# A change to a kernel

A Trainium2 kernel in Tile. Each change is traced through the code before it is run; then its result is given, and at the end why.

## The inputs

From the reference program:

~~~python
kernel_name = 'mk_decoder_preln_d2_seqx_r8_9a8519'
~~~

The reference program's inputs, by name, type and shape:

~~~text
x: float32 [16, 256, 128]
ctx_1024: float32 [16, 64, 128]
L0_attn_Wq: float32 [128, 1024]
L0_attn_Wk: float32 [128, 1024]
L0_attn_Wv: float32 [128, 1024]
L0_attn_Wo: float32 [1024, 128]
L0_attn_bo: float32 [128]
L0_xattn_W_lin: float32 [256, 128]
L0_xattn_b_lin: float32 [128]
L0_xattn_W_gate: float32 [256, 128]
L0_xattn_b_gate: float32 [128]
L0_ffn_ln_gamma: float32 [128]
L0_ffn_ln_beta: float32 [128]
L0_ffn_router_w: float32 [128, 8]
L0_ffn_gate_up_w: float32 [8, 128, 1024]
L0_ffn_down_w: float32 [8, 512, 128]
L0_ffn_shared_gate_up_w: float32 [128, 256]
L0_ffn_shared_down_w: float32 [128, 128]
L1_attn_qkv_w: float32 [384, 128]
L1_attn_qkv_b: float32 [384]
L1_attn_out_w: float32 [128, 128]
L1_attn_out_b: float32 [128]
L1_xattn_w_q: float32 [128, 128]
L1_xattn_w_kv: float32 [256, 128]
L1_xattn_w_out: float32 [128, 128]
L1_xattn_b_out: float32 [128]
L1_ffn_gate_w: float32 [128, 8]
L1_ffn_wg: float32 [8, 128, 64]
L1_ffn_wu: float32 [8, 128, 64]
L1_ffn_wd: float32 [8, 64, 128]
L1_ffn_sg: float32 [128, 128]
L1_ffn_su: float32 [128, 128]
L1_ffn_sd: float32 [128, 128]
~~~

## The kernel

This version passes the check below. Parts that the changes do not touch are left out, as marked.

~~~python
import math
from contextlib import ExitStack
import concourse.bass as bass
import concourse.tile as tile
from concourse import mybir
from concourse.masks import make_identity
from concourse._compat import with_exitstack
F32 = mybir.dt.float32
I32 = mybir.dt.int32
AF = mybir.ActivationFunctionType
ALU = mybir.AluOpType
AX = mybir.AxisListType
PSUM = bass.MemoryType.PSUM
P = 128
B, N, D = 16, 256, 128
S = 64
T = B * N
CH = 512
NCHUNK = T // CH
TPC = CH // P
H = 16
E = 8
LN_EPS = 1e-5
BIG = 1e30
def pipelined(units, stages, lags, background=()):
# ... lines 26 to 28 left out
        for stage, lag in zip(stages, lags):
# ... lines 30 to 33 left out
    for piece in background:
        piece()
@with_exitstack
def kernel_body(ctx: ExitStack, tc: tile.TileContext, a: dict, out: bass.AP):
    nc = tc.nc
    const = ctx.enter_context(tc.tile_pool(name="const", bufs=1))
    resid = ctx.enter_context(tc.tile_pool(name="resid", bufs=1))
    work = ctx.enter_context(tc.tile_pool(name="work", bufs=2))
    small = ctx.enter_context(tc.tile_pool(name="small", bufs=4))
    def load(pool, shape, src, tag, queue=None):
# ... lines 44 to 58 left out
    ident = const.tile([P, P], F32, tag="ident", name="ident")
# ... lines 60 to 62 left out
    nhalf = const.tile([P, TPC], F32, tag="nhalf", name="nhalf")
# ... lines 64 to 67 left out
        st = small.tile([P, TPC, 6], F32, tag="ln_st", name=f"st_{tag}")
        mv = small.tile([P, TPC, 2], F32, tag="ln_mv", name=f"mv_{tag}")
# ... lines 70 to 73 left out
        ve = small.tile([P, TPC], F32, tag="ln_ve", name=f"ve_{tag}")
        nc.gpsimd.tensor_scalar(ve, mv[:, :, 1], LN_EPS, None, ALU.add)
        rstd = small.tile([P, TPC], F32, tag="ln_rstd", name=f"rstd_{tag}")
        nc.gpsimd.tensor_tensor(rstd, ve, nhalf, ALU.pow)
        return mv, rstd
    def normalise(dst, src, tag):
        mv, rstd = layernorm_stats(src, tag)
# ... lines 81 to 85 left out
    def transposed(psum_pool, ptag, src, tag):
        ps = psum_pool.tile([P, CH], F32, tag=ptag, name=f"tp_{tag}")
        for t in range(TPC):
            nc.tensor.transpose(ps[:, t * P : (t + 1) * P], src[:, t, :], ident)
        return ps
    def normed_T(dst, psum_pool, ptag, c, tag, xn=None):
        if xn is None:
            xn = work.tile([P, TPC, D], F32, tag="xn", name=f"xn_{tag}")
        normalise(xn, x[c], tag)
        nc.scalar.copy(dst, transposed(psum_pool, ptag, xn, tag))
    with ExitStack() as ph:
        DH = 64
        NPAIR = H // 2
        wpool = ph.enter_context(tc.tile_pool(name="w_a0", bufs=1))
# ... lines 100 to 107 left out
        strip = wpool.tile([P, H, 2 * P], F32, tag="strip", name="strip0")
# ... lines 109 to 122 left out
        xtp = ph.enter_context(tc.tile_pool(name="xt_a0", bufs=2))
        qkvp = ph.enter_context(tc.tile_pool(name="qkv_a0", bufs=2))
        pp = ph.enter_context(tc.tile_pool(name="p_a0", bufs=10))
        ps_s = ph.enter_context(tc.tile_pool(name="ps_s0", bufs=4, space=PSUM))
        ps_m = ph.enter_context(tc.tile_pool(name="ps_m0", bufs=3, space=PSUM))
        ps_o = ph.enter_context(tc.tile_pool(name="ps_o0", bufs=1, space=PSUM))
        NQ = H // 4
        xnT, qkv, oT, probs, probsT = {}, {}, {}, {}, {}
        def prep(c):
            xnT[c] = xtp.tile([P, CH], F32, tag="xnT", name=f"xnT0_{c}")
            normed_T(xnT[c], ps_m, "m", c, f"a0_{c}")
            nc.gpsimd.tensor_tensor(
                x[c], x[c], bob.unsqueeze(1).to_broadcast([P, TPC, D]), ALU.add
            )
        def qk_piece(b, pair, which):
            if b not in qkv:
                qkv[b] = (
                    qkvp.tile([P, NPAIR, N], F32, tag="q", name=f"q0_{b}"),
                    qkvp.tile([P, NPAIR, N], F32, tag="k", name=f"k0_{b}"),
                    qkvp.tile([P, 2, H * DH], F32, tag="v", name=f"v0_{b}"),
                )
            lo = (b % 2) * N
            w = (wq, wk)[which]
            ps = ps_m.tile([P, 2, N], F32, tag="m", name=f"pqk0_{b}_{pair}")
            for u in range(2):
                nc.tensor.matmul(
                    ps[:, u, :], w[:, (pair + u) * P : (pair + u + 1) * P],
                    xnT[b // 2][:, lo : lo + N], start=True, stop=True,
                )
            dst = qkv[b][which][:, pair : pair + 2, :]
            if which == 0:
                nc.scalar.activation(dst, ps, AF.Copy, scale=-(DH**-0.5))
            elif pair % 4 == 0:
                nc.scalar.copy(dst, ps)
            else:
                nc.vector.tensor_copy(dst, ps)
        def v_piece(b, jt, half):
            lo = (b % 2) * N
            ps = ps_m.tile([P, 512], F32, tag="m", name=f"pv0_{b}_{jt}_{half}")
            cols = slice(half * 512, half * 512 + 512)
            nc.tensor.matmul(
                ps, xnT[b // 2][:, lo + jt * P : lo + (jt + 1) * P], wv[:, cols],
                start=True, stop=True,
            )
            if jt == 0:
                nc.scalar.copy(qkv[b][2][:, jt, cols], ps)
            else:
                nc.vector.tensor_copy(qkv[b][2][:, jt, cols], ps)
        def scores(u):
            b, qd = u
            q, k, _ = qkv[b]
            heads = range(4 * qd, 4 * qd + 4)
            ps = {h: ps_s.tile([P, 3 * P], F32, tag="s", name=f"s0_{b}_{h}") for h in heads}
            for pair in (2 * qd, 2 * qd + 1):
                for cols, iq, nk in (
                    (slice(0, P), slice(0, P), P), (slice(P, 3 * P), slice(P, N), N)
                ):
                    for h in (2 * pair, 2 * pair + 1):
                        rows = slice((h % 2) * DH, (h % 2 + 1) * DH)
                        nc.tensor.matmul(
                            ps[h][:, cols], q[rows, pair, iq], k[rows, pair, 0:nk],
                            start=True, stop=True,
                        )
            for h in heads:
                softmax(b, h, ps[h])
        def softmax(b, h, ps):
            pr = pp.tile([P, 3 * P], F32, tag="pr", name=f"p0_{b}_{h}")
            nm = small.tile([P, 2], F32, tag="nm0", name=f"nm0_{b}_{h}", bufs=10)
# ... lines 191 to 201 left out
            for it, cols, _ in parts:
                nc.scalar.activation(
                    pr[:, cols], pr[:, cols], AF.Exp, bias=nm[:, it : it + 1], scale=-1.0,
                    accum_out=sm[:, it : it + 1],
# ... lines 206 to 212 left out
        def flip(u):
            b, qd = u
            for h in range(4 * qd, 4 * qd + 4):
                pr = probs.pop((b, h))
                ps = ps_m.tile([P, 3 * P], F32, tag="m", name=f"t0_{b}_{h}")
                for blk in range(3):
                    cols = slice(blk * P, (blk + 1) * P)
                    nc.tensor.transpose(ps[:, cols], pr[:, cols], ident)
                pT = pp.tile([P, 3 * P], F32, tag="pT", name=f"pT0_{b}_{h}")
                nc.vector.tensor_copy(pT, ps)
                probsT[b, h] = pT
        def values(u):
            b, qd = u
            v = qkv[b][2]
            if qd == 0:
                oT[b] = qkvp.tile([P, NPAIR, N], F32, tag="oT", name=f"oT0_{b}")
            po = ps_o.tile([P, 2, N], F32, tag="o", name=f"o0_{b}_{qd}")
            for i in range(2):
                pair = 2 * qd + i
                for jt, c0 in ((0, 0), (1, P)):
                    for h in (2 * pair, 2 * pair + 1):
                        rows = slice((h % 2) * DH, (h % 2 + 1) * DH)
                        pT = probsT[b, h]
                        nc.tensor.matmul(
                            po[rows, i, c0:N], v[:, jt, h * DH : (h + 1) * DH],
                            pT[:, 0:N] if jt == 0 else pT[:, N:],
                            start=(jt == 0), stop=(jt == 1),
                        )
            for h in range(4 * qd, 4 * qd + 4):
                del probsT[b, h]
            nc.scalar.copy(oT[b][:, 2 * qd : 2 * qd + 2, :], po)
        def project_out(b):
# ... lines 245 to 251 left out
            xs = x[b // 2][:, (b % 2) * 2 : (b % 2) * 2 + 2, :]
            nc.vector.tensor_tensor(xs, xs, ps, ALU.add)
        with tc.manual_schedule(engines={mybir.EngineType.PE}):
# ... lines 255 to 264 left out
            units = [(b, qd) for b in range(B) for qd in range(NQ)]
            for i in range(len(units) + 2):
                b, qd = divmod(i, NQ)
                nxt = b + 1
                first, second = [], []
# ... lines 270 to 288 left out
    wpool = ctx.enter_context(tc.tile_pool(name="w_rest", bufs=1))
# ... lines 290 to 321 left out
    wo1 = wpool.tile([P, D], F32, tag="wo1", name="wo1")
    for s4 in range(4):
        for g in range(4):
            at, h = (s4 * 4 + g) * 8, 4 * g + (g + s4) % 4
# ... lines 326 to 358 left out
    with ExitStack() as ph:
        hold = ph.enter_context(tc.tile_pool(name="hold_x0", bufs=1))
# ... lines 361 to 372 left out
        xn, xnT, wcT = {}, {}, {}
        def prep(c):
            xn[c] = hold.tile([P, TPC, D], F32, tag=f"xn{c}", name=f"xnx0_{c}")
            xnT[c] = hold.tile([P, CH], F32, tag=f"xnT{c}", name=f"xnTx0_{c}")
            wcT[c] = hold.tile([P, CH], F32, tag=f"wcT{c}", name=f"wcT_{c}")
            normed_T(xnT[c], ps_t, "t", c, f"x0_{c}", xn[c])
        def attend(c):
# ... lines 380 to 401 left out
            for k in range(2):
                rows = slice(k * S, (k + 1) * S)
# ... lines 404 to 415 left out
        def gate(c):
            ht = wk2.tile([P, TPC, D], F32, tag="ht", name=f"ht_{c}")
            gt = wk2.tile([P, TPC, D], F32, tag="gt", name=f"gt_{c}")
            for th in range(TPC // 2):
# ... lines 420 to 427 left out
                ts2 = slice(th * 2, th * 2 + 2)
# ... lines 429 to 431 left out
            nc.gpsimd.tensor_tensor(df, xn[c], ht, ALU.subtract)
            nc.gpsimd.tensor_tensor(df, df, gt, ALU.mult)
            nc.vector.tensor_tensor(ht, ht, df, ALU.add)
            nc.vector.tensor_tensor(x[c], x[c], ht, ALU.add)
        prep(0)
        for c in range(NCHUNK):
            if c + 1 < NCHUNK:
                prep(c + 1)
            attend(c)
        for c in range(NCHUNK):
            gate(c)
    def route(lg, tag):
        def bc(t):
            return t.unsqueeze(2).to_broadcast([P, TPC, E])
        def new(what, shape=(P, TPC, E)):
            return small.tile(list(shape), F32, tag=f"r_{what}", name=f"{what}_{tag}", bufs=2)
        def first_max(src, k):
            m = new(f"m{k}", (P, TPC))
            nc.vector.tensor_reduce(m, src, AX.X, ALU.max)
            eq = new(f"eq{k}")
            nc.vector.tensor_tensor(eq, src, bc(m), ALU.is_equal)
            nc.vector.tensor_tensor(eq, eq, rev, ALU.mult)
# ... lines 454 to 459 left out
        nc.vector.scalar_tensor_tensor(rest, oh1, -BIG, lg, ALU.mult, ALU.add)
        m2, oh2 = first_max(rest, 2)
        dm = new("dm", (P, TPC))
        nc.vector.tensor_tensor(dm, m2, m1, ALU.subtract)
        e2 = new("e2", (P, TPC))
        nc.scalar.activation(e2, dm, AF.Exp)
        w1 = new("w1", (P, TPC))
        nc.vector.tensor_scalar(w1, e2, 1.0, None, ALU.add)
        nc.vector.reciprocal(w1, w1)
        w2 = new("w2", (P, TPC))
        nc.vector.tensor_tensor(w2, e2, w1, ALU.mult)
        nc.vector.tensor_tensor(oh1, oh1, bc(w1), ALU.mult)
        nc.vector.tensor_tensor(oh2, oh2, bc(w2), ALU.mult)
        comb = new("comb")
        nc.vector.tensor_tensor(comb, oh1, oh2, ALU.add)
        return comb
    def logits_of(psum_pool, ptag, srcT, rw, tag):
# ... lines 477 to 481 left out
        lg = small.tile([P, TPC, E], F32, tag="r_lg", name=f"lgs_{tag}", bufs=2)
        nc.vector.tensor_copy(lg, pl)
        return lg
    def weights_T(dst, psum_pool, ptag, comb, tag):
        pc = psum_pool.tile([E, CH], F32, tag=ptag, name=f"cT_{tag}")
        for t in range(TPC):
            nc.tensor.matmul(
                pc[:, t * P : (t + 1) * P], comb[:, t, :], ident, start=True, stop=True
            )
        nc.vector.tensor_copy(dst, pc)
    with ExitStack() as ph:
        xtp = ph.enter_context(tc.tile_pool(name="xt_f0", bufs=2))
# ... lines 494 to 496 left out
        ps_m = ph.enter_context(tc.tile_pool(name="ps_mf0", bufs=2, space=PSUM))
        ps_y = ph.enter_context(tc.tile_pool(name="ps_yf0", bufs=2, space=PSUM))
        xT, cT, mid = {}, {}, {}
        def prep1(c):
            xn = work.tile([P, TPC, D], F32, tag="xn", name=f"xnf0_{c}")
            normalise(xn, x[c], f"f0a_{c}")
            xn2 = work.tile([P, TPC, D], F32, tag="xn2", name=f"xn2f0_{c}")
            normalise(xn2, xn, f"f0b_{c}")
            mid[c] = xn2
        def prep2(c):
            xT[c] = xtp.tile([P, CH], F32, tag="xT", name=f"xTf0_{c}")
            ps = transposed(ps_m, "m", mid.pop(c), f"f0_{c}")
            nc.vector.tensor_scalar(xT[c], ps, gam, bet, ALU.mult, ALU.add)
        def prep3(c):
            mid[c] = route(logits_of(ps_m, "m", xT[c], rw0, f"f0_{c}"), f"f0_{c}")
        def prep4(c):
            cT[c] = xtp.tile([E, CH], F32, tag="cT", name=f"cTf0_{c}")
            weights_T(cT[c], ps_m, "m", mid.pop(c), f"f0_{c}")
        def experts(c):
            py = ps_y.tile([P, CH], F32, tag="y", name=f"yf0_{c}")
            pending = []
            state = {}
            def down(last):
                w, hh, first = pending.pop(0)
                nc.tensor.matmul(py, w, hh, start=first, stop=last)
            def piece(n, e, f):
                if e == E:
                    wg, wu, wd, xe = sgu0[:, 0:P], sgu0[:, P:], sdn0, xT[c]
                else:
                    if f == 0:
                        pc = ps_m.tile([P, CH], F32, tag="m", name=f"cb0_{c}_{e}")
                        nc.tensor.matmul(pc, sel0[:, e, :], cT[c], start=True, stop=True)
                        state["xe"] = wk3.tile([P, CH], F32, tag="xe", name=f"xe_{c}_{e}")
                        nc.vector.tensor_tensor(state["xe"], xT[c], pc, ALU.mult)
                    xe = state["xe"]
                    wg = gu0[:, e, f * P : (f + 1) * P]
                    wu = gu0[:, e, F0 + f * P : F0 + (f + 1) * P]
                    wd = dn0[:, e * NF0 + f, :]
                pg = ps_g.tile([P, CH], F32, tag="g", name=f"g0_{c}_{n}")
                pu = ps_u.tile([P, CH], F32, tag="u", name=f"u0_{c}_{n}")
                nc.tensor.matmul(pg, wg, xT[c], start=True, stop=True)
                nc.tensor.matmul(pu, wu, xe, start=True, stop=True)
                if len(pending) > 1:
                    down(False)
                gs = wk3.tile([P, CH], F32, tag="gs", name=f"gs0_{c}_{n}")
                nc.vector.tensor_scalar(gs, pg, -10.0, 10.0, ALU.max, ALU.min)
                nc.scalar.activation(gs, gs, AF.Silu)
                hh = wk3.tile([P, CH], F32, tag="hh", name=f"hh0_{c}_{n}", bufs=4)
                nc.vector.tensor_tensor(hh, gs, pu, ALU.mult)
                pending.append((wd, hh, n == 0))
            def finish():
                while pending:
                    down(len(pending) == 1)
                ys = wk3.tile([P, TPC, P], F32, tag="ys", name=f"ys0_{c}")
                nc.scalar.copy(ys, py.rearrange("p (t q) -> p t q", t=TPC))
                ps = transposed(ps_m, "m", ys, f"y0_{c}")
                nc.vector.tensor_tensor(
                    x[c], x[c], ps.rearrange("p (t d) -> p t d", t=TPC), ALU.add
                )
            order = [(E, 0)] + [(e, f) for e in range(E) for f in range(NF0)]
            return [lambda n=n, e=e, f=f: piece(n, e, f) for n, (e, f) in enumerate(order)], finish
        for step in (prep1, prep2, prep3, prep4):
            step(0)
        for c in range(NCHUNK):
            pieces, finish = experts(c)
            for n, piece in enumerate(pieces):
                piece()
                if c + 1 < NCHUNK:
                    for at, step in ((8, prep1), (14, prep2), (18, prep3), (26, prep4)):
                        if n == at:
                            step(c + 1)
            finish()
    moe0.close()
    def project_out(b, po, w, bias, sb_pool, psum_pool, tag):
        oT = sb_pool.tile([P, N], F32, tag="oT", name=f"oT_{tag}_{b}")
        nc.scalar.copy(oT, po)
        ps = psum_pool.tile([P, 2, D], F32, tag="m", name=f"y_{tag}_{b}")
        for it in range(2):
            nc.tensor.matmul(
                ps[:, it, :], oT[:, it * P : (it + 1) * P], w, start=True, stop=False
            )
            nc.tensor.matmul(ps[:, it, :], ones[0:1, 0:P], bias, start=False, stop=True)
        xs = x[b // 2][:, (b % 2) * 2 : (b % 2) * 2 + 2, :]
        nc.vector.tensor_tensor(xs, xs, ps, ALU.add)
    with ExitStack() as ph:
        DH1 = D // H
        NQ = H // 4
# ... lines 584 to 590 stand in the diff
        strip = cp.tile([P, H, 3 * P], F32, tag="strip", name="strip1")
        disti = cp.tile([P, 3 * P], I32, tag="disti", name="disti1")
        nc.gpsimd.iota(disti, [[-1, 3 * P]], base=P, channel_multiplier=1)
        dist = cp.tile([P, 3 * P], F32, tag="dist", name="dist1")
        ndist = cp.tile([P, 3 * P], F32, tag="ndist", name="ndist1")
        nc.vector.tensor_copy(dist, disti)
        nc.vector.tensor_scalar(ndist, dist, -1.0, None, ALU.mult)
        nc.vector.tensor_tensor(dist, dist, ndist, ALU.max)
        for h in range(H):
            nc.vector.tensor_scalar(strip[:, h, :], dist, 0.5**h, None, ALU.mult)
        vpad = []
        for i in range(2):
            vp = cp.tile([P, 2, H, 32], F32, tag=f"vpad{i}", name=f"vpad{i}")
            nc.gpsimd.memset(vp, 0.0)
            nc.gpsimd.memset(vp[:, :, :, DH1], 1.0)
            vpad.append(vp)
        bvb = cp.tile([P, D], F32, tag="bvb", name="bvb1")
        bob = cp.tile([P, D], F32, tag="bob", name="bob1")
# ... lines 609 to 634 stand in the diff
                    nc.scalar.activation(
                        dst, ps[:, u, :], AF.Identity, bias=bqs[:, g0 + u : g0 + u + 1],
                        scale=qscale,
                    )
                else:
# ... lines 640 to 795 stand in the diff
        kbp = ph.enter_context(tc.tile_pool(name="kb_x1", bufs=2))
        pp = ph.enter_context(tc.tile_pool(name="p_x1", bufs=3))
        ptp = ph.enter_context(tc.tile_pool(name="pt_x1", bufs=2))
        ps_s = ph.enter_context(tc.tile_pool(name="ps_sx1", bufs=2, space=PSUM))
        ps_t = ph.enter_context(tc.tile_pool(name="ps_tx1", bufs=1, space=PSUM))
        ps_o = ph.enter_context(tc.tile_pool(name="ps_ox1", bufs=1, space=PSUM))
        ps_m = ph.enter_context(tc.tile_pool(name="ps_mx1", bufs=1, space=PSUM))
        wq_u = cp.tile([P, D], F32, tag="wq_u", name="wq_u")
        wk_u = cp.tile([P, D], F32, tag="wk_u", name="wk_u")
        for dst, src in ((wq_u, wqx), (wk_u, wkx)):
            nc.vector.tensor_copy(
                dst.rearrange("p (g r d) -> p g r d", g=4, r=4),
                src.rearrange("p g (r k) -> p g r k", r=4)[:, :, :, 0:DH1],
            )
        hmask = cp.tile([P, H], F32, tag="hmask", name="hmask")
        nc.gpsimd.memset(hmask, 1.0)
        nc.gpsimd.affine_select(
            hmask, hmask, [[-DH1, H]], ALU.is_ge, 0.0, base=0, channel_multiplier=1
        )
        nc.gpsimd.affine_select(
            hmask, hmask, [[DH1, H]], ALU.is_ge, 0.0, base=DH1 - 1, channel_multiplier=-1
        )
        boxb = cp.tile([P, D], F32, tag="boxb", name="boxb")
        pb = ps_m.tile([P, D], F32, tag="m", name="pboxb")
        nc.tensor.matmul(pb, ones[0:1, 0:P], box, start=True, stop=True)
        nc.scalar.copy(boxb, pb)
        kT = cp.tile([P, B * S], F32, tag="kT", name="kTx")
        for half in range(2):
            cols = slice(half * 512, (half + 1) * 512)
            ps = ps_m.tile([P, 512], F32, tag="m", name=f"pkx_{half}")
            nc.tensor.matmul(ps, wk_u, ctxT[:, cols], start=True, stop=True)
            nc.scalar.copy(kT[:, cols], ps)
        vbd = cp.tile([P, B, 2, 4, S], F32, tag="vbd", name="vbd")
        nc.gpsimd.memset(vbd, 0.0)
        for b4 in range(0, B, 4):
            ps = ps_m.tile([P, 4, 2, 4, 2, DH1], F32, tag="m", name=f"pvx_{b4}")
            for k in range(4):
                b = b4 + k
                for u in range(2):
                    nc.tensor.matmul(
                        ps[u * S : (u + 1) * S, k, :, :, :, :].rearrange(
                            "p a m u d -> p (a m u d)"
                        ),
                        ctxT[:, b * S : (b + 1) * S], wvx, start=True, stop=True,
                    )
            for u in range(2):
                for m in range(4):
                    c0 = 2 * DH1 * m + DH1 * u
                    rows = slice(u * S, (u + 1) * S)
                    nc.vector.tensor_copy(
                        vbd[rows, b4 : b4 + 4, :, m, c0 : c0 + DH1], ps[rows, :, :, m, u, :]
                    )
        qx, kb, live = {}, {}, {}
        def prep(c):
            xnT = xtp.tile([P, CH], F32, tag="xnT", name=f"xnTx1_{c}")
            normed_T(xnT, ps_m, "m", c, f"x1_{c}")
            nc.gpsimd.tensor_tensor(
                x[c], x[c], boxb.unsqueeze(1).to_broadcast([P, TPC, D]), ALU.add
            )
            ps = ps_m.tile([P, CH], F32, tag="m", name=f"pqx_{c}")
            nc.tensor.matmul(ps, wq_u, xnT, start=True, stop=True)
            qx[c] = xtp.tile([P, CH], F32, tag="qx", name=f"qx_{c}")
            nc.scalar.activation(qx[c], ps, AF.Copy, scale=DH1**-0.5)
        def keys(b):
            kb[b] = kbp.tile([P, H, S], F32, tag="kb", name=f"kb_{b}")
            nc.gpsimd.tensor_tensor(
                kb[b],
                kT[:, b * S : (b + 1) * S].unsqueeze(1).to_broadcast([P, H, S]),
                hmask.unsqueeze(2).to_broadcast([P, H, S]),
                ALU.mult,
            )
        def scores(u):
            b, it = u
            lo = (b % 2) * N + it * P
            ps = ps_s.tile([P, H, S], F32, tag="s", name=f"sx_{b}_{it}")
            for half in range(2):
                hs = slice(half * 8, half * 8 + 8)
                nc.tensor.matmul(
                    ps[:, hs, :], qx[b // 2][:, lo : lo + P], kb[b][:, hs, :],
                    start=True, stop=True,
                )
            nm = small.tile([P, H], F32, tag="nmx", name=f"nmx_{b}_{it}")
            nc.vector.tensor_reduce(nm, ps, AX.X, ALU.max, negate=True)
            pr = pp.tile([P, H, S], F32, tag="pr", name=f"px_{b}_{it}")
            nc.vector.tensor_tensor(pr, ps, nm.unsqueeze(2).to_broadcast([P, H, S]), ALU.add)
            nc.scalar.activation(pr, pr, AF.Exp)
            sm = small.tile([P, H], F32, tag="smx", name=f"smx_{b}_{it}")
            nc.vector.tensor_reduce(sm, pr, AX.X, ALU.add)
            nc.vector.reciprocal(sm, sm)
            nc.gpsimd.tensor_tensor(pr, pr, sm.unsqueeze(2).to_broadcast([P, H, S]), ALU.mult)
            live[u] = pr
        def flip(u):
            b, it = u
            pr = live.pop(u)
            ps = ps_t.tile([P, 8, P], F32, tag="t", name=f"tx_{b}_{it}")
            for m in range(8):
                nc.tensor.transpose(
                    ps[:, m, :], pr[:, 2 * m : 2 * m + 2, :].rearrange("p h j -> p (h j)"), ident
                )
            if it == 0:
                live[b, "pT"] = ptp.tile([P, 8, 2, P], F32, tag="pT", name=f"pTx_{b}")
            nc.scalar.copy(live[b, "pT"][:, :, it, :], ps)
        def values(u):
            b, it = u
            if it == 0:
                return
            pT = live.pop((b, "pT"))
            po = ps_o.tile([P, N], F32, tag="o", name=f"ox_{b}")
            for m in range(4):
                for half in range(2):
                    nc.tensor.matmul(
                        po[half * S : (half + 1) * S, :], vbd[:, b, half, m, :],
                        pT[:, half * 4 + m, :, :].rearrange("p t i -> p (t i)"),
                        start=(m == 0), stop=(m == 3),
                    )
            oT = pp.tile([P, N], F32, tag="oT", name=f"oTx_{b}", bufs=2)
            nc.scalar.copy(oT, po)
            ps = ps_m.tile([P, 2, D], F32, tag="m", name=f"yx_{b}")
            for it in range(2):
                nc.tensor.matmul(
                    ps[:, it, :], oT[:, it * P : (it + 1) * P], wox, start=True, stop=True
                )
            xs = x[b // 2][:, (b % 2) * 2 : (b % 2) * 2 + 2, :]
            nc.vector.tensor_tensor(xs, xs, ps, ALU.add)
        keys(0)
        prep(0)
        todo = []
        for b in range(B):
            slot = [lambda: None] * 2
            if b + 1 < B:
                if b % 2 == 1:
                    slot[0] = lambda b=b: (keys(b + 1), prep((b + 1) // 2))
# ... lines 928 to 930 left out
        pipelined(
            [(b, it) for b in range(B) for it in range(2)], (scores, flip, values), (0, 2, 3),
            todo,
        )
    with ExitStack() as ph:
        xtp = ph.enter_context(tc.tile_pool(name="xt_f1", bufs=2))
# ... lines 937 to 939 left out
        ps_m = ph.enter_context(tc.tile_pool(name="ps_mf1", bufs=2, space=PSUM))
# ... lines 941 to 943 left out
        def prep1(c):
            xT[c] = xtp.tile([P, CH], F32, tag="xT", name=f"xTf1_{c}")
            normed_T(xT[c], ps_m, "m", c, f"f1_{c}")
        def prep2(c):
            mid[c] = route(logits_of(ps_m, "m", xT[c], rw1, f"f1_{c}"), f"f1_{c}")
        def prep3(c):
            cT[c] = xtp.tile([E, CH], F32, tag="cT", name=f"cTf1_{c}")
# ... lines 951 to 987 left out
        last = None
        for c in range(NCHUNK):
# ... lines 990 to 996 left out
            last = (c, hb)
# ... lines 998 to 1008 left out
def _laid_out(inputs):
# ... lines 1010 to 1016 left out
    bias = np.asarray(inputs["L1_attn_qkv_b"]).reshape(16, 3, 8)
    w = [w[:, i].reshape(128, 128).T for i in range(3)]
    bias = [bias[:, i].reshape(1, 128) for i in range(3)]
# ... lines 1020 to 1045 left out
~~~

## The check

Each version is built for the chip and then run in the instruction-level simulator with its race detector on. The run must end, and the outputs must be finite and agree with the reference within bounds. A version can fail by a data race, a semaphore race, a deadlock, NaN or inf, wrong values, a read of memory that it has not written, or a refusal by the build. The simulator fills memory that was never written with NaN and refuses most reads of bytes that still belong to an earlier tile. Tile gives a tile its slot at its first write; tiles of one tag take their slots in the order in which the code first writes them, while other ready work may be reordered; a deadlock over slots is found when the kernel is built. The race detector takes semaphore waits and drains, with what follows from them, as order. Queue order serves between TensorE's matmuls and transposes, except in the row-tile case below; on another engine it does not order a compute instruction's write after an earlier compute instruction's read, whatever the distance. It also counts as data races, when nothing orders them, two engines on one PSUM bank and 32-partition quadrant, reads included; two matmuls from different row tiles of one tiling mode into one bank and quadrant; and two Pool instructions in which different Q7 cores both read or both write the same 16 partitions, the cores being counted from each operand's start partition. A wait on an engine's compute instruction covers its earlier compute instructions. Most reads of SBUF or PSUM bytes last written under another tensor's name are refused, padding included.

## Change 1, to the kernel above

~~~diff
--- before.py
+++ after.py
@@ -584,7 +584,7 @@
         cp = ph.enter_context(tc.tile_pool(name="c_a1", bufs=1))
         xtp = ph.enter_context(tc.tile_pool(name="xt_a1", bufs=2))
         qkvp = ph.enter_context(tc.tile_pool(name="qkv_a1", bufs=2))
-        pp = ph.enter_context(tc.tile_pool(name="p_a1", bufs=10))
+        pp = ph.enter_context(tc.tile_pool(name="p_a1", bufs=8))
         ps_s = ph.enter_context(tc.tile_pool(name="ps_s1", bufs=4, space=PSUM))
         ps_m = ph.enter_context(tc.tile_pool(name="ps_m1", bufs=3, space=PSUM))
         ps_o = ph.enter_context(tc.tile_pool(name="ps_o1", bufs=1, space=PSUM))
@@ -609,26 +609,53 @@
         qscale = -1.0 / math.sqrt(DH1)
         bqs = cp.tile([P, 4], F32, tag="bqs", name="bqs1")
         nc.vector.tensor_scalar(bqs, bqk1[:, 0:4], qscale, None, ALU.mult)
-        xnT, qk, oa, on, probs, probsT = {}, {}, {}, {}, {}, {}
-        def prep(c):
-            xnT[c] = xtp.tile([P, CH], F32, tag="xnT", name=f"xnT1_{c}")
-            normed_T(xnT[c], ps_m, "m", c, f"a1_{c}")
+        xnT, qk, oa, on, lnv = {}, {}, {}, {}, {}
+        ps_of, pr_of, nm_of, tp_of, pT_of, o_of, m_of = ({} for _ in range(7))
+        def stats(c, t0):
+            if t0 == 0:
+                lnv[c] = small.tile([P, TPC, 2], F32, tag="ln_mv0", name=f"mv_a1_{c}", bufs=2)
+            for t in (t0, t0 + 1):
+                st = small.tile([P, 6], F32, tag="ln_st0", name=f"st_a1_{c}_{t}")
+                nc.vector.bn_stats(st, x[c][:, t, :])
+                nc.vector.bn_aggr(lnv[c][:, t, :], st)
+        def normed(c):
+            mv = lnv.pop(c)
+            ve = small.tile([P, TPC], F32, tag="ln_ve0", name=f"ve_a1_{c}", bufs=2)
+            nc.gpsimd.tensor_scalar(ve, mv[:, :, 1], LN_EPS, None, ALU.add)
+            rstd = small.tile([P, TPC], F32, tag="ln_rstd0", name=f"rstd_a1_{c}", bufs=2)
+            nc.gpsimd.tensor_tensor(rstd, ve, nhalf, ALU.pow)
+            xn = work.tile([P, TPC, D], F32, tag="xn", name=f"xn_a1_{c}")
+            for t in range(TPC):
+                nc.gpsimd.tensor_scalar(
+                    xn[:, t, :], x[c][:, t, :], mv[:, t, 0:1], rstd[:, t : t + 1],
+                    ALU.subtract, ALU.mult,
+                )
             nc.gpsimd.tensor_tensor(
                 x[c], x[c], bob.unsqueeze(1).to_broadcast([P, TPC, D]), ALU.add
             )
-        def qk_piece(b, which, g0):
+            lnv[c] = xn
+        def turn(c):
+            m_of["x", c] = transposed(ps_m, "m", lnv.pop(c), f"a1_{c}")
+        def turned(c):
+            xnT[c] = xtp.tile([P, CH], F32, tag="xnT", name=f"xnT1_{c}")
+            nc.scalar.copy(xnT[c], m_of.pop(("x", c)))
+        def qk_mm(b, which, g0):
             if b not in qk:
                 qk[b] = (
                     qkvp.tile([P, 4, N], F32, tag="q", name=f"q1_{b}"),
                     qkvp.tile([P, 4, N], F32, tag="k", name=f"k1_{b}"),
                 )
             lo = (b % 2) * N
-            ps = ps_m.tile([P, 2, N], F32, tag="m", name=f"pqk1_{b}_{which}_{g0}")
+            ps = m_of["qk", b, which, g0] = ps_m.tile(
+                [P, 2, N], F32, tag="m", name=f"pqk1_{b}_{which}_{g0}"
+            )
             for u in range(2):
                 nc.tensor.matmul(
                     ps[:, u, :], wqk1[:, which, g0 + u, :], xnT[b // 2][:, lo : lo + N],
                     start=True, stop=True,
                 )
+        def qk_out(b, which, g0):
+            ps = m_of.pop(("qk", b, which, g0))
             for u in range(2):
                 dst = qk[b][which][:, g0 + u, :]
                 if which == 0:
@@ -640,156 +667,202 @@
                     nc.vector.tensor_scalar(
                         dst, ps[:, u, :], bqk1[:, 4 + g0 + u : 5 + g0 + u], None, ALU.add
                     )
-        def v_piece(b):
+        def v_mm(b):
             lo = (b % 2) * N
-            ps = ps_m.tile([P, 2, H, DH1], F32, tag="m", name=f"pv1_{b}")
+            ps = m_of["v", b] = ps_m.tile([P, 2, H, DH1], F32, tag="m", name=f"pv1_{b}")
             for jt in range(2):
                 nc.tensor.matmul(
                     ps[:, jt, :, :].rearrange("p h d -> p (h d)"),
                     xnT[b // 2][:, lo + jt * P : lo + (jt + 1) * P], wv1, start=True, stop=True,
                 )
+        def v_out(b):
             bv = bvb.rearrange("p (h d) -> p h d", h=H).unsqueeze(1)
             nc.vector.tensor_tensor(
-                vpad[b % 2][:, :, :, 0:DH1], ps, bv.to_broadcast([P, 2, H, DH1]), ALU.add
-            )
-        def heads_of(s4):
-            return [(4 * g + (g + s4) % 4, g, (g + s4) % 4) for g in range(4)]
-        def scores(u):
-            b, s4 = u
-            q, k = qk[b]
-            quad = heads_of(s4)
-            ps = {h: ps_s.tile([P, 2, N], F32, tag="s", name=f"s1_{b}_{h}") for h, _, _ in quad}
-            for two in (quad[0:2], quad[2:4]):
-                for it in range(2):
-                    for h, g, r in two:
-                        rows = slice(r * 32, (r + 1) * 32)
-                        nc.tensor.matmul(
-                            ps[h][:, it, :], q[rows, g, it * P : (it + 1) * P], k[rows, g, :],
-                            start=True, stop=True,
-                        )
-            for h, _, _ in quad:
-                pr = pp.tile([P, 2, N], F32, tag="pr", name=f"p1_{b}_{h}")
-                nm = small.tile([P, 2], F32, tag="nm1", name=f"nm1_{b}_{h}", bufs=10)
-                for it in range(2):
-                    nc.vector.tensor_tensor_reduce(
-                        out=pr[:, it, :], in0=ps[h][:, it, :],
-                        in1=strip[:, h, (1 - it) * P : (1 - it) * P + N],
-                        scale=1.0, scalar=3e38, op0=ALU.add, op1=ALU.min,
-                        accum_out=nm[:, it : it + 1],
-                    )
-                for it in range(2):
-                    nc.scalar.activation(
-                        pr[:, it, :], pr[:, it, :], AF.Exp, bias=nm[:, it : it + 1], scale=-1.0
-                    )
-                probs[b, h] = pr
-        def flip(u):
-            b, s4 = u
-            for h, g, _ in heads_of(s4):
-                pr = probs.pop((b, h))
-                ps = ps_m.tile([P, 2, N], F32, tag="m", name=f"t1_{b}_{h}")
-                for it in range(2):
-                    for jt in range(2):
-                        nc.tensor.transpose(
-                            ps[:, jt, it * P : (it + 1) * P], pr[:, it, jt * P : (jt + 1) * P],
-                            ident,
-                        )
-                pT = pp.tile([P, 2, N], F32, tag="pT", name=f"pT1_{b}_{h}")
-                if g % 2:
-                    nc.scalar.copy(pT, ps)
-                else:
-                    nc.vector.tensor_copy(pT, ps)
-                probsT[b, h] = pT
-        def values(u):
-            b, s4 = u
-            if s4 == 0:
-                oa[b] = qkvp.tile([P, NQ, N], F32, tag="oa", name=f"oa1_{b}")
-            po = ps_o.tile([P, N], F32, tag="o", name=f"o1_{b}_{s4}")
-            for jt in range(2):
-                for h, g, _ in heads_of(s4):
-                    nc.tensor.matmul(
-                        po[g * 32 : (g + 1) * 32, :], vpad[b % 2][:, jt, h, :],
-                        probsT[b, h][:, jt, :], start=(jt == 0), stop=(jt == 1),
-                    )
-            for h, _, _ in heads_of(s4):
-                del probsT[b, h]
-            nc.scalar.copy(oa[b][:, s4, :], po)
-        def normalise_out(b, it):
-            if it == 0:
-                on[b] = qkvp.tile([P, 2, H, DH1], F32, tag="on", name=f"on1_{b}")
-            ps = ps_m.tile([P, NQ, 4, 32], F32, tag="m", name=f"tn1_{b}_{it}")
+                vpad[b % 2][:, :, :, 0:DH1], m_of.pop(("v", b)),
+                bv.to_broadcast([P, 2, H, DH1]), ALU.add,
+            )
+        def norm_mm(b, it):
+            ps = m_of["n", b, it] = ps_m.tile(
+                [P, NQ, 4, 32], F32, tag="m", name=f"tn1_{b}_{it}"
+            )
             for s4 in range(NQ):
                 nc.tensor.transpose(
                     ps[:, s4, :, :].rearrange("p g k -> p (g k)"),
                     oa[b][:, s4, it * P : (it + 1) * P], ident,
                 )
-            ps = ps.rearrange("p s g k -> p (s g) k")
+        def norm_out(b, it):
+            if it == 0:
+                on[b] = qkvp.tile([P, 2, H, DH1], F32, tag="on", name=f"on1_{b}")
+            ps = m_of.pop(("n", b, it)).rearrange("p s g k -> p (s g) k")
             rs = small.tile([P, H], F32, tag="rs1", name=f"rs1_{b}_{it}")
             nc.vector.reciprocal(rs, ps[:, :, DH1])
             nc.vector.tensor_tensor(
                 on[b][:, it, :, :], ps[:, :, 0:DH1],
                 rs.unsqueeze(2).to_broadcast([P, H, DH1]), ALU.mult,
             )
-        def project(b):
-            src = on.pop(b)
-            ps = ps_m.tile([P, 2, P], F32, tag="m", name=f"onT1_{b}")
+        def on_mm(b):
+            ps = m_of["on", b] = ps_m.tile([P, 2, P], F32, tag="m", name=f"onT1_{b}")
             for it in range(2):
                 nc.tensor.transpose(
-                    ps[:, it, :], src[:, it, :, :].rearrange("p h d -> p (h d)"), ident
-                )
-            oT = qkvp.tile([P, 2, P], F32, tag="oT", name=f"oT1_{b}")
-            nc.scalar.copy(oT, ps)
-            return oT
-        def add_out(b, oT):
-            ps = ps_m.tile([P, 2, D], F32, tag="m", name=f"y1_{b}")
+                    ps[:, it, :], on[b][:, it, :, :].rearrange("p h d -> p (h d)"), ident
+                )
+        def on_out(b):
+            on[b] = qkvp.tile([P, 2, P], F32, tag="oT", name=f"oT1_{b}")
+            nc.scalar.copy(on[b], m_of.pop(("on", b)))
+        def y_mm(b):
+            ps = m_of["y", b] = ps_m.tile([P, 2, D], F32, tag="m", name=f"y1_{b}")
             for it in range(2):
-                nc.tensor.matmul(ps[:, it, :], oT[:, it, :], wo1, start=True, stop=True)
+                nc.tensor.matmul(ps[:, it, :], on[b][:, it, :], wo1, start=True, stop=True)
+        def y_out(b):
             xs = x[b // 2][:, (b % 2) * 2 : (b % 2) * 2 + 2, :]
-            nc.vector.tensor_tensor(xs, xs, ps, ALU.add)
-        with tc.manual_schedule(engines={mybir.EngineType.PE}):
+            nc.vector.tensor_tensor(xs, xs, m_of.pop(("y", b)), ALU.add)
+        def heads_of(s4):
+            return [(4 * g + (g + s4) % 4, g, (g + s4) % 4) for g in range(4)]
+        def scores(u):
+            b, s4, it = u
+            q, k = qk[b]
+            ps = ps_of[u] = [
+                ps_s.tile([P, 2, N], F32, tag="s", name=f"s1_{b}_{s4}_{it}_{i}")
+                for i in range(2)
+            ]
+            for h, g, r in heads_of(s4):
+                rows = slice(r * 32, (r + 1) * 32)
+                nc.tensor.matmul(
+                    ps[g % 2][:, g // 2, :], q[rows, g, it * P : (it + 1) * P], k[rows, g, :],
+                    start=True, stop=True,
+                )
+        def pair_of(u, i):
+            return [heads_of(u[1])[i][0], heads_of(u[1])[i + 2][0]]
+        def greatest(u, i):
+            b, s4, it = u
+            pr = pr_of[u, i] = pp.tile([P, 2, N], F32, tag="pr", name=f"p1_{b}_{s4}_{it}_{i}")
+            nm = nm_of[u, i] = small.tile(
+                [P, 2], F32, tag="nm1", name=f"nm1_{b}_{s4}_{it}_{i}", bufs=8
+            )
+            for j, h in enumerate(pair_of(u, i)):
+                nc.vector.tensor_tensor_reduce(
+                    out=pr[:, j, :], in0=ps_of[u][i][:, j, :],
+                    in1=strip[:, h, (1 - it) * P : (1 - it) * P + N],
+                    scale=1.0, scalar=3e38, op0=ALU.add, op1=ALU.min,
+                    accum_out=nm[:, j : j + 1],
+                )
+        def exponentials(u, i):
+            pr, nm = pr_of[u, i], nm_of.pop((u, i))
+            for j in range(2):
+                nc.scalar.activation(
+                    pr[:, j, :], pr[:, j, :], AF.Exp, bias=nm[:, j : j + 1], scale=-1.0
+                )
+        def flip(u, i):
+            b, s4, it = u
+            pr = pr_of.pop((u, i))
+            ps = tp_of[u, i] = ps_m.tile(
+                [P, 2, 2, P], F32, tag="m", name=f"t1_{b}_{s4}_{it}_{i}"
+            )
+            for j in range(2):
+                for jt in range(2):
+                    nc.tensor.transpose(
+                        ps[:, j, jt, :], pr[:, j, jt * P : (jt + 1) * P], ident
+                    )
+        def flipped(u, i):
+            b, s4, it = u
+            if it == 0:
+                pT_of[b, s4, i] = pp.tile(
+                    [P, 2, 2, N], F32, tag=f"pT{i}", name=f"pT1_{b}_{s4}_{i}", bufs=3
+                )
+            dst = pT_of[b, s4, i][:, :, :, it * P : (it + 1) * P]
+            copy = nc.vector.tensor_copy if i == 0 else nc.scalar.copy
+            copy(dst, tp_of.pop((u, i)))
+        def values(u):
+            b, s4, _ = u
+            po = o_of[b, s4] = ps_o.tile([P, N], F32, tag="o", name=f"o1_{b}_{s4}")
+            for jt in range(2):
+                for h, g, _ in heads_of(s4):
+                    nc.tensor.matmul(
+                        po[g * 32 : (g + 1) * 32, :], vpad[b % 2][:, jt, h, :],
+                        pT_of[b, s4, g % 2][:, g // 2, jt, :], start=(jt == 0), stop=(jt == 1),
+                    )
+        def values_out(u):
+            b, s4, _ = u
+            if s4 == 0:
+                oa[b] = qkvp.tile([P, NQ, N], F32, tag="oa", name=f"oa1_{b}")
+            nc.scalar.copy(oa[b][:, s4, :], o_of.pop((b, s4)))
+        ordered = {
+            mybir.EngineType.PE, mybir.EngineType.DVE, mybir.EngineType.Activation
+        }
+        with tc.manual_schedule(engines=ordered):
             for dst, src in ((bvb, bv1), (bob, bo1)):
                 pb = ps_m.tile([P, D], F32, tag="m", name="pbias1")
                 nc.tensor.matmul(pb, ones[0:1, 0:P], src, start=True, stop=True)
                 nc.scalar.copy(dst, pb)
-            prep(0)
+            for t0 in (0, 2):
+                stats(0, t0)
+            normed(0)
+            turn(0)
+            turned(0)
             for g0 in (0, 2):
                 for which in range(2):
-                    qk_piece(0, which, g0)
-            v_piece(0)
-            units = [(b, s4) for b in range(B) for s4 in range(NQ)]
-            held = {}
-            for i in range(len(units) + 5):
-                b, s4 = divmod(i, NQ)
-                nxt = b + 1
-                first, second = [], []
-                if nxt < B:
-                    if s4 == 0:
-                        first.append(lambda: qk_piece(nxt, 0, 0))
-                        second.append(lambda: qk_piece(nxt, 1, 0))
-                    elif s4 == 1:
-                        first.append(lambda: qk_piece(nxt, 0, 2))
-                    elif s4 == 2:
-                        first.append(lambda: qk_piece(nxt, 1, 2))
-                    else:
-                        first.append(lambda: v_piece(nxt))
-                if s4 == 2 and nxt + 1 < B and (nxt + 1) % 2 == 0:
-                    first.append(lambda: prep((nxt + 1) // 2))
-                if 1 <= b <= B:
-                    if s4 == 2:
-                        second.append(lambda: normalise_out(b - 1, 0))
-                        second.append(lambda: normalise_out(b - 1, 1))
-                    elif s4 == 3:
-                        first.append(lambda: held.update(o=project(b - 1)))
-                        second.append(lambda: add_out(b - 1, held["o"]))
-                if i < len(units):
-                    scores(units[i])
-                for piece in first:
-                    piece()
-                if 0 <= i - 1 < len(units):
-                    flip(units[i - 1])
-                for piece in second:
-                    piece()
-                if 0 <= i - 2 < len(units):
-                    values(units[i - 2])
+                    qk_mm(0, which, g0)
+                    qk_out(0, which, g0)
+            v_mm(0)
+            v_out(0)
+            units = [(b, s4, it) for b in range(B) for s4 in range(NQ) for it in range(2)]
+            n = len(units)
+            for i in range(n + 8):
+                b, p = divmod(i, 2 * NQ)
+                nxt, last = b + 1, b - 1
+                def at(lag):
+                    return units[i - lag] if 0 <= i - lag < n else None
+                pieces = []
+                if p < 4 and nxt < B:
+                    key = (nxt, p % 2, p // 2 * 2)
+                    out = (None, lambda: qk_out(*key))
+                    pieces.append((lambda: qk_mm(*key), *(out if p % 2 == 0 else out[::-1])))
+                if p in (4, 5) and last >= 0:
+                    pieces.append(
+                        (lambda: norm_mm(last, p - 4), lambda: norm_out(last, p - 4), None)
+                    )
+                if p == 6 and last >= 0:
+                    pieces.append((lambda: on_mm(last), None, lambda: on_out(last)))
+                if p == 6 and b % 2 == 0 and b // 2 + 1 < NCHUNK:
+                    c = b // 2 + 1
+                    pieces.append((lambda: turn(c), None, lambda: turned(c)))
+                if p == 7 and last >= 0:
+                    pieces.append((lambda: y_mm(last), lambda: y_out(last), None))
+                if p == 7 and nxt < B:
+                    pieces.append((lambda: v_mm(nxt), lambda: v_out(nxt), None))
+                if at(4) and at(4)[2] == 1:
+                    values(at(4))
+                for mm, _, _ in pieces:
+                    mm()
+                if at(2):
+                    flip(at(2), 0)
+                if at(0):
+                    scores(at(0))
+                if at(2):
+                    flip(at(2), 1)
+                if at(1):
+                    greatest(at(1), 0)
+                    greatest(at(1), 1)
+                for _, out_v, _ in pieces:
+                    if out_v:
+                        out_v()
+                if at(2):
+                    flipped(at(2), 0)
+                if b % 2 == 0 and b // 2 + 1 < NCHUNK:
+                    if p in (0, 2):
+                        stats(b // 2 + 1, p)
+                        if p == 2:
+                            normed(b // 2 + 1)
+                for _, _, out_a in pieces:
+                    if out_a:
+                        out_a()
+                if at(1):
+                    exponentials(at(1), 0)
+                    exponentials(at(1), 1)
+                if at(2):
+                    flipped(at(2), 1)
+                if at(4) and at(4)[2] == 1:
+                    values_out(at(4))
     with ExitStack() as ph:
         cp = ph.enter_context(tc.tile_pool(name="c_x1", bufs=1))
         xtp = ph.enter_context(tc.tile_pool(name="xt_x1", bufs=2))
~~~

### Trace

1. The diff, hunk by hunk.
- Hunk 1: `p_a1` goes from 10 to 8 bufs (tag `pr`).
- Hunk 2: `prep` splits into `stats`, `normed`, `turn`, `turned`, with new `small` tags `ln_mv0`, `ln_st0`, `ln_ve0`, `ln_rstd0`. The normalising `tensor_scalar` and the `bob` add sit on GpSimd. `qk_piece` splits into `qk_mm` and `qk_out`.
- Hunk 3, pieces: `v`, `norm`, `on` and `y` each split into a matmul half and an evacuation half, all on tag `m` (3 PSUM slots).
- Hunk 3, units: a unit is now `(b, s4, it)`. `scores` takes two tag `s` tiles `[P,2,N]` per unit, written at `ps[g % 2][:, g // 2, :]`. `flip` uses `[P,2,2,P]` tiles on `m`. Tags `pT0` and `pT1` are `[P,2,2,N]` with bufs 3. `values_out` is split off.
- Hunk 3, schedule: the manual order now covers PE, DVE and ACT, and the loop has 128 + 8 trips.

2. Banks of the `s` tiles. `[P,2,N]` fp32 is 2·256·4 = 2048 bytes, exactly one bank. Before the change each head had its own tile `ps[h]`, and both matmuls into it used the same `rows`. Now `ps[0]` receives g = 0 and g = 2, and `ps[1]` receives g = 1 and g = 3.

3. Row tiles in `scores`. `r = (g + s4) % 4` and `rows = slice(r * 32, (r + 1) * 32)`. Each matmul has K = 32 and M = 128, so it is a row tile at partition 32r that writes all four quadrants of its bank. For trip i = 0, unit (0,0,0):
- g=0: rows 0:32 → `ps[0][:, 0, :]`
- g=1: rows 32:64 → `ps[1][:, 0, :]`
- g=2: rows 64:96 → `ps[0][:, 1, :]`
- g=3: rows 96:128 → `ps[1][:, 1, :]`

For s4 = 3 the r values are 3, 0, 1, 2, so `ps[0]` gets row tiles 96 and 32. For the last unit (15,3,1) it is the same. The values of r for g and g+2 differ by 2 in every unit.

4. Does anything order g=0 before g=2? They write disjoint columns, 0:256 and 256:512, and read different partitions of `q` and `k`, so no data dependency joins them. The four matmuls are issued back to back with no wait written between them, and `manual_schedule` fixes only their issue order. Between these two TensorE instructions, which write one tile, Tile supplies queue order alone, and the check excludes queue order across row tiles of one tiling mode in one bank and quadrant. The Trainium skill, "PSUM — Partial Sum Buffer", states that different row tiles must not access one bank at once, that software has to synchronise them, and that a different address within the bank and quadrant still collides. The g=1 matmul in between goes to another bank and carries no wait on g=0. Finding: two matmuls from different row tiles of one tiling mode write one bank and quadrant unordered, first at trip i = 0.

5. The build comes before any run, so the next question is whether tag `m` can deadlock with 3 slots under the fixed PE, DVE and ACT orders. Within a trip PE issues `values`, the pieces' matmuls, `flip 0`, `scores`, `flip 1`.
- p=0..5: one piece plus two flips is 3 tiles. The piece takes the slot of an earlier trip's tile, whose evacuation stands earlier in program order.
- p=6, b even, b ≥ 2: `on_mm` (A), `turn` (B), `flip 0` (C), `flip 1` (D) make 4 tiles. D waits for a release. C is freed by `flipped(at(2), 0)` on DVE, which stands behind `greatest(at(1))`, and that needs only the previous trip's `scores`. A is freed by `on_out` on ACT, which stands before `exponentials` and `flipped(.,1)` and needs only A's transposes. The `oT` tag has 2 slots, and the older one was read by `y_mm` earlier. D therefore proceeds.
- p=7: `y_mm`, `v_mm` and two flips make 4 tiles. `y_out` runs on DVE after `greatest` and needs only `y_mm`, so D gets that slot.

No cycle forms on `m`.

6. Other slots.
- `s`, 4 slots: trip i holds units i−1 and i, two tiles each. Unit i−2 was released by `greatest` in trip i−1.
- `pr`, 8 slots: written at lag 1 and read at lag 2, so at most 4 are live.
- `nm1`: freed in the trip that writes it.
- `pT0`, `pT1`, 3 slots each: first written at trip u+2 for it=0, read by `values` at trip (u+1)+4 = u+5. The next tile starts at u+4 and the third at u+6, so at most 2 are live.
- `o`, 1 slot: `values_out` closes each trip that opened it.
- `q`, `k`, 2 slots: batch b+1 is written at p=0..3 of b, after the last `scores` of b−1.

PSUM is 4 + 3 + 1 = 8 banks, with every tile at most 2 KiB. In SBUF the pool went from 20·2 KiB = 40 KiB to 8·2 + 6·4 = 40 KiB, so it is unchanged.

7. `vpad[b % 2]`: can `v_out(nxt)` overwrite values still needed? It runs at p=7 of b and shares the buffer of b−1. The last `values` for b−1 is unit 8(b−1)+7 at trip 8b+3, which is p=3. That read precedes the write in program order, and Tile tracks the write after read on the tile. The first read for `nxt` is at trip 8·nxt+5.

8. `oa`, `on` and `x`. `values_out` for s4=3 of b−1 runs at p=3, before `norm_mm(last, 0)` at p=4. `on[b]` is filled at p=4 and 5, transposed at p=6, rebound to `oT`, and read by `y_mm` at p=7. The tail trips 128..135 have b=16 and last=15, and cover p=4..7. `values` for unit 127 runs at trip 131. `xnT[c]` is written at p=6 of b=2c−2 and first read by `qk_mm(2c, ...)` at p=0 of b=2c−1. `stats` covers t=0,1 at p=0 and t=2,3 at p=2, all before `normed`. The lambdas run inside their own trip, so `key` and `c` are current.

9. Indices and engines. `pair_of(u, i)` gives the heads of g=i and g=i+2, which matches `ps[i][:, j, :]` with j = g//2. `values` reads `pT_of[b, s4, g % 2][:, g // 2, jt, :]`, which agrees with the layout. For `which == 0` (p even) `qk_out` is placed in the ACT position, otherwise in the DVE position. Each `m` tile is read by a single engine. The GpSimd instructions in `normed` touch only SBUF, and all operands start at partition 0, so each core keeps its own 16 partitions. The body of the old `normalise` is left out, so `bn_stats` and the GpSimd pointer-scalar form cannot be compared with it. In `values` the outputs are column tiles with K = 128, not row tiles.

10. Weighing. Steps 5 and 6 found no slot cycle and no growth in space, so the build is expected to finish, with a small residual doubt over the tight `m` tag. Steps 7 to 9 found every read preceded by its write. The fault of step 4 does not depend on the schedule: it arises in the first `scores` call and in all 128 units. The forecast is a data race, the PSUM bank conflict between row tiles 0 and 64 writing `ps[0]`.

Verdict before the run: it fails with a data race (chance of passing: 6 in 100).

### Result

The version failed with a data race.

~~~text
PsumBankConflict: PSUM bank conflict (core 0): PE WRITE(s1_0_0_0_0_11871) and the earlier PE WRITE(s1_0_0_0_0_11871) both use PSUM bank 0, partitions 0-31, and nothing orders them: the earlier instruction is PE instruction #3588 and engine PE is only synchronized with PE instructions through #3583. PSUM collision: two Tensor Engine matmuls from different row tiles (stationary operands at SBUF partitions 0 and 64, tiling mode 32x128) write the same PSUM bank quadrant (partitions 0-127 and 0-127) without ordering. The PE array runs different row tiles of one tiling mode concurrently; on trn2 this is NRT error 1004 (PSUM_COLLISION) at 4 or more fp32 columns per matmul and silently wrong sums at 1-2 columns.
Prior Instruction I-11873 :  PE Matmult out=[dt.float32@s1_0_0_0_0_11871_set:[[512, 128], [1, 256]]] in=[dt.float32@k1_0_11841_set:[[1024, 32], [1, 256]], dt.float32@q1_0_11840_set:[[1024, 32], [1, 128]]] start_tensor_calc=True stop_tensor_calc=True tile_size=(32, 128) tile_position=(0, 0) 
Current Instruction I-11875 :  PE Matmult wait:S[DVE_49]>=2406 out=[dt.float32@s1_0_0_0_0_11871_set+256:[[512, 128], [1, 256]]] in=[dt.float32@k1_0_11841_set+66048:[[1024, 32], [1, 256]], dt.float32@q1_0_11840_set+66048:[[1024, 32], [1, 128]]] start_tensor_calc=True stop_tensor_calc=True tile_size=(32, 128) tile_position=(64, 0)  update:S[PE_49]++1
~~~

## Trying a fix

Step 4 found it: in `scores`, the unordered PE writes #3588 (I-11873, tile_position (0, 0)) and I-11875 (tile_position (64, 0)) are g=0 and g=2 in bank 0, tile `s1_0_0_0_0`. The repair must give heads g and g+2 one row tile, with `wo1` loaded in the same head order.

~~~diff
--- before.py
+++ after.py
@@ -323,5 +323,5 @@
     for s4 in range(4):
         for g in range(4):
-            at, h = (s4 * 4 + g) * 8, 4 * g + (g + s4) % 4
+            at, h = (s4 * 4 + g) * 8, 4 * g + (g % 2 + s4) % 4
             nc.sync.dma_start(wo1[at : at + 8, :], a["L1_attn_wo"][h * 8 : h * 8 + 8, :])
     bo1 = load(wpool, [1, D], a["L1_attn_out_b"].rearrange("(o d) -> o d", o=1), "bo1", nc.scalar)
@@ -718,5 +718,5 @@
             nc.vector.tensor_tensor(xs, xs, m_of.pop(("y", b)), ALU.add)
         def heads_of(s4):
-            return [(4 * g + (g + s4) % 4, g, (g + s4) % 4) for g in range(4)]
+            return [(4 * g + (g % 2 + s4) % 4, g, (g % 2 + s4) % 4) for g in range(4)]
         def scores(u):
             b, s4, it = u
~~~

Now g and g+2 share `r = (g % 2 + s4) % 4`, so each `s` bank gets one row tile and queue order serves. For every g, s4 = 0..3 still covers all four r, so all 16 heads occur once. Slots and instruction counts stay equal. The risks are the left-out load after `at, h`, which likely copies head h's rows to `at`, and a later fault that the first one hid. Both seem small. Chance of passing: 87 in 100.

The patched version passed the check.

The run confirms the cause; the patch was not run on a chip. The load that the try calls left out and only likely to copy head rows is printed in the patch's context lines: it copies `a["L1_attn_wo"][h * 8 : h * 8 + 8, :]` to `wo1[at : at + 8, :]`. The patch cures: within a unit each bank gets one row tile. A later unit with another `s4` may bring another row tile to the same bank, but its writes wait for the reads in `greatest`, which come after the earlier matmuls. A unit gives up using four row tiles and uses two. "The repair must give heads g and g+2 one row tile" is too strong: separate tiles per head, or a wait, would also do. No other printed place needs mending.

## Why change 1 failed

The deciding rule stands in the message and in the Trainium skill, "PSUM — Partial Sum Buffer": different row tiles must not write one bank and quadrant together, and software must order them. Before the change, `ps[h]` gave each head its own bank, both writes using the same `rows`.

A run on a chip would be expected to end in an error: that page reports error 1004 from four fp32 columns per matmul, and these write 256; not run on hardware.

The trace in hindsight. Step 4 decided it, on the bank size of step 2 and the row tiles of step 3. Step 5 is false at "p=0..5: one piece plus two flips is 3 tiles": for b=0 at p=0,1, b=0 at p=4,5 and b=15 at p=0..3 the count is 1 or 2, and the tail trips have 2 at p=0,1, none at p=2,3 and 1 at p=4,5; 3 is the maximum. Its counts of 4 are maxima too: at p=6 `b // 2 + 1 < NCHUNK` fails for b=14, which leaves 3, and for b=16, which leaves 1; at p=7 b=0 and b=15 have 3 and b=16 has 1. Step 10's "no growth in space" holds for `p_a1` but not for `small`, where the four new tags outweigh the two `nm1` slots saved, by a few hundred bytes per partition at most. Step 8's places for the write of `xnT[c]` and its first read hold for c of 1 and more; for c=0 both stand before the loop. Step 9 left `bn_stats` and the GpSimd pointer-scalar form open, parts of `layernorm_stats` and `normalise` being left out; both ran in the patched version without a report. The first build finished, settling the doubt over tag `m` in step 10. The patched version ran through all the batches and passed, which bears out what steps 7 and 8 conclude, and the check reported no second fault.

To carry over. When a change packs several matmul outputs into one PSUM tile, list the operand start partition and K of every matmul that uses only some of the array's rows (K of 32 or 64, for instance) and writes each bank: two different row tiles of one tiling mode that write the same quadrant of a bank need separate banks, or a wait or an explicit drain that orders them, even at disjoint columns. Regrouping the heads so that each bank's writers share one row tile also serves, if every consumer of the head order follows.
